# A change to a kernel

A Trainium2 kernel in raw Bass. Each change is traced through the code before it is run; then its result is given, and at the end why.

## The inputs

From the reference program:

~~~python
kernel_name = 'mk_early_fusion_embed_d1_tok_img1024_r4_a88a71'
~~~

The reference program's inputs, by name, type and shape:

~~~text
x: float32 [8, 64, 256, 4]
x_txt: int32 [8, 128]
L0_tok_Wq_w: float32 [64, 64]
L0_tok_Wq_b: float32 [64]
L0_tok_Wk_w: float32 [64, 64]
L0_tok_Wk_b: float32 [64]
L0_tok_Wv_w: float32 [64, 64]
L0_tok_Wv_b: float32 [64]
L0_tok_w_bias: float32 [256, 256]
L0_tok_out_w: float32 [256, 256]
L0_tok_out_b: float32 [256]
L0_tok_ln_g: float32 [256]
L0_tok_ln_b: float32 [256]
L0_tok_local_mask: bool [256, 256]
L0_txt_W_E: float32 [50257, 256]
L0_attn_Wq: float32 [256, 256]
L0_attn_bq: float32 [256]
L0_attn_Wk: float32 [256, 256]
L0_attn_bk: float32 [256]
L0_attn_Wv: float32 [256, 256]
L0_attn_bv: float32 [256]
L0_attn_Wo: float32 [256, 256]
L0_attn_bo: float32 [256]
L0_attn_emb_rel_k: float32 [1, 9, 16]
L0_attn_emb_rel_v: float32 [1, 9, 16]
L0_ffn_Wg: float32 [8, 256, 256]
L0_ffn_Wu: float32 [8, 256, 256]
L0_ffn_Wd: float32 [8, 256, 256]
L0_ffn_Wr: float32 [256, 8]
L0_ffn_temperature: float32 [1]
~~~

## The kernel

This version passes the check below. Parts that the changes do not touch are left out, as marked.

~~~python
from contextlib import ExitStack
import numpy as np
import concourse.bass as bass
from concourse import mybir
F32 = mybir.dt.float32
F32R = mybir.dt.float32r
BF16 = mybir.dt.bfloat16
I32 = mybir.dt.int32
U8 = mybir.dt.uint8
ALU = mybir.AluOpType
ACT = mybir.ActivationFunctionType
AX = mybir.AxisListType.X
# ... lines 13 to 16 left out
KT = E // P
HSLOTS = 4
TXT = 128
T = L + TXT
TT = T // P
IT = L // P
AH, AD = 16, 16
WIN = 4
NJ = 2 * WIN + 1
NE = 8
FI = 256
FT = FI // P
# ... lines 29 to 33 left out
BL = 64
# ... lines 35 to 37 left out
BT = P
WB = BT + 2 * WIN
ROWB = WB * AH
RJ = NJ * AH
HH = AH // KT
HJ = NJ * HH
BPITCH = BL * ROW + BL * AH
LEAD = 8192
BAND = LEAD + (T // BL) * BPITCH + 8192
PAD = WIN
TP = T + 2 * PAD
GRP = 4
PTS = 6
VC = AD + 1
EPS = 1e-5
ITEMS = AH * TT // 2
WINS = P // BL
N_LOADS = (6, 4, 10 + 3 + NJ)
N_ZERO = 6
# ... lines 57 to 63 stand in the diff
FILL_MAXIMA = [0, 1, 1] + [0, 0, 1] * 7
# ... lines 65 to 71 stand in the diff
CENTER = float(np.float32(1.0 / np.e))
class Signal:
    def __init__(self, sem, n, unit=1, first=0):
        self.sem, self.n, self.unit, self.first = sem, n, unit, first
    def at(self, b, k):
        return b * (self.n * self.unit) + k * self.unit + self.first
def fusion_block(nc, a, out):
    ctx = ExitStack()
    def sb(name, shape, dt=F32):
        return ctx.enter_context(nc.sbuf_tensor(name, shape, dt))
    def ps(name, shape, dt=F32):
        return ctx.enter_context(nc.psum_tensor(name, shape, dt))
    def sem(name):
        return ctx.enter_context(nc.semaphore(name))
    def sig(name, n, unit=1, first=0):
        return Signal(sem(name), n, unit, first)
    with ctx:
# ... lines 89 to 91 left out
        earlier = sb("earlier", [P, NE, NE])
# ... lines 93 to 108 left out
        rel_v = sb("rel_v", [HJ, HH, AD])
        wg_hi = sb("wg_hi", [P, NE, KT, FI], F32R)
        wg_lo = sb("wg_lo", [P, NE, KT, FI], F32R)
        wu_hi = sb("wu_hi", [P, NE, KT, FI], F32R)
        wu_lo = sb("wu_lo", [P, NE, KT, FI], F32R)
        w_d = sb("w_d", [P, NE, FT, E])
        w_r = sb("w_r", [P, KT, NE])
        wr_hi = sb("wr_hi", [P, KT, NE], F32R)
        wr_lo = sb("wr_lo", [P, KT, NE], F32R)
# ... lines 118 to 128 left out
        o_sb = sb("o_sb", [P, AH // GRP, T])
# ... lines 130 to 132 left out
        wgt = sb("wgt", [P, TT, NE])
# ... lines 134 to 141 left out
        one = sb("one", [P, 1])
# ... lines 143 to 145 left out
        def zone(start, *dims, rows=P):
            n = int(np.prod(dims))
            v = Z[0:rows, start:start + n]
            names = "abcd"[:len(dims)]
            if len(dims) > 1:
                v = v.rearrange(f"p ({' '.join(names)}) -> p {' '.join(names)}",
                                **{c: d for c, d in zip(names[1:], dims[1:])})
            return v
        p_t = zone(0, PTS, TT, TP)[:, :, :, PAD:PAD + T]
        ek, ekv = zone(0, IT, E), zone(512, IT, E)
        eq, dd, y_t = zone(1024, KT, L), zone(1536, KT, L), zone(2048, KT, L)
        xn = zone(4928, TT, E)
        xn_t = zone(5696, KT, T)
        qf, kf = zone(2304, KT, T), zone(3072, KT, T)
        rest = zone(4928, KT, T)
# ... lines 161 to 168 stand in the diff
        xn2 = zone(5600, TT, E)
        rt = [zone(6400 + 32 * i, TT, NE) for i in range(9)]
        rsum = zone(6700, TT)
        rpair = zone(6720, TT, NE, NE)
        rpair2 = zone(6920, TT, NE, NE)
        emb_k_rows = zone(7640, NJ)
        row_head, w_in = zone(7700, AH // KT), zone(6528, 2, KT, E)
        emb_v_rows, half_head = zone(7656, AD, rows=HJ), zone(7672, HH, rows=HJ)
        rel_log_b = Z[:, 4272:4272 + TT * RJ // 2].bitcast(BF16).rearrange("p (i r) -> p i r", i=TT)
        BAND_AT = ZF - TT * ROWB // 2
        band_t = Z[:, BAND_AT:ZF].bitcast(BF16).rearrange("p (i w h) -> p i w h", i=TT, h=AH)
        band_h = Z[:, 0:TT * ROWB // 2].bitcast(BF16).rearrange("p (i h w) -> p i h w", i=TT, h=AH)
        S = ps("S", [P, 8, 512])
        O, G, U = S[:, 3], S[:, 6], S[:, 7]
        D = S[:, 4:6]
# ... lines 184 to 212 left out
        hid_ready, hid_second = sig("hid_ready", 3), sig("hid_second", 2)
# ... lines 214 to 223 left out
        band_t_in, band_s_in = sig("band_t_in", 1, 16), sig("band_s_in", WINS, 16)
# ... lines 225 to 230 left out
        sc_add = sig("sc_add", WINS * ITEMS)
        exp_done = sig("exp_done", ITEMS)
        win_done = sig("win_done", WINS * AH // 2)
        pv_done = sig("pv_done", AH // GRP)
        o_copied = sig("o_copied", AH // GRP)
        win_out = sig("win_out", P // BS, 16)
        relw_in = sig("relw_in", 3, 16)
        rw_pe, rw_act = sig("rw_pe", 2), sig("rw_act", 2)
        ot_pe = sig("ot_pe", TT)
        or_pe = sig("or_pe", KT)
        att_dve = sig("att_dve", 2 * TT + 2 * KT)
        at_pe, at_act = sig("at_pe", 2), sig("at_act", 2)
# ... lines 243 to 251 left out
        gate_pe, up_pe = sig("gate_pe", NE * FT), sig("up_pe", NE * FT)
        silu_done = sig("silu_done", NE * FT)
        h_done = sig("h_done", NE * FT)
        down_pe = sig("down_pe", 2 * NE)
        acc_done = sig("acc_done", NE * TT, first=1)
# ... lines 257 to 260 left out
        for e in range(NE):
            parts_e = [("down", e, 0), ("down", e, 1)]
            n = FT * e + HSLOTS
            if n < FT * NE:
                parts_e += [("gate", n), ("up", n), ("gate", n + 1), ("up", n + 1)]
            units += parts_e
        after = {"up": "hidden", "down": "accumulate"}
# ... lines 268 to 270 left out
        def schedule(attention, ffn, more=True):
            left = list(units) if ffn else []
            steps = []
            late, owed = [], []
            seen = {"up": 0, "down": 0}
            def flush():
                while late:
                    steps.append(late.pop(0))
            def fill(n):
                for _ in range(min(n, len(left))):
                    unit = left.pop(0)
                    flush()
                    if owed and unit[0] == "down" and unit[2]:
                        steps.append(owed.pop())
                    steps.append(unit)
                    if unit[0] in after:
                        late.append((after[unit[0]],) + unit[1:])
                        seen[unit[0]] += 1
            if not attention:
                steps += [("residual",), ("turn_x2",), ("router",)]
                fill(3)
                steps += [("router_zone",), ("router_rank",), ("router_order",), ("router_pick",)]
# ... lines 293 to 298 stand in the diff
                if name not in LATE_STEPS or ffn:
                    steps.append((name,))
                fill(n)
                if name == "turn_norm" and not ffn:
                    steps.append(("prepare",))
            if not ffn:
                steps.append(("weights",))
            for n in range(ITEMS):
                steps.append(("maxima", n))
                if not ffn and n in WEIGHTS_MAXIMA:
                    steps.append(("more_weights", WEIGHTS_MAXIMA.index(n)))
                fill(FILL_MAXIMA[n])
                if n == ITEMS // 2 + 1:
                    flush()
                    steps.append(("negate", 0, dict(seen)))
                    owed.append(("negated", 0))
            flush()
            steps.append(("negate", 1, dict(seen)))
            owed[:] = [("negated", 1)]
            fill(FILL_NEGATE)
            flush()
            if more:
                steps.append(("fetch",))
            for n in range(ITEMS):
                steps.append(("attend", n, dict(seen)))
                if n == ITEMS - 1:
                    steps.append(("values", AH // GRP - 1, VALUE_TILES[0], dict(seen)))
                g, at = divmod(n - 7, 6)
                if g >= 0 and at < TT:
                    steps.append(("values", g, VALUE_TILES[at], dict(seen)))
                if n >= 9 and (n - 9) % 6 == 0:
                    steps.append(("copy", (n - 9) // 6))
                if not ffn and n in WEIGHTS_ATTEND:
                    steps.append(("more_weights", len(WEIGHTS_MAXIMA) + WEIGHTS_ATTEND.index(n)))
            if not ffn:
                steps.append(("weights_ready",))
# ... lines 335 to 344 stand in the diff
                assert order.index("router_pick") < order.index("accumulate")
                assert order.index("turn_x2") < order.index("gate")
            return steps
        LATE_STEPS = ("residual", "turn_x2", "router", "router_zone", "router_rank", "router_order", "router_pick",
                      "gate", "up", "down", "hidden", "accumulate", "store")
        def rounds(engine, parts):
            def do(step, b, f):
                part = parts.get(step[0])
                if part is not None:
                    part(f if step[0] in LATE_STEPS else b, *step[1:])
            for s in schedule(True, False):
                do(s, 0, None)
            with engine.Fori(1, NB - 1) as b:
                for s in schedule(True, True):
                    do(s, b, b - 1)
            for s in schedule(True, True, False):
                do(s, NB - 1, NB - 2)
            for s in schedule(False, True):
                do(s, None, NB - 1)
        def acc_of(parts):
            return TT * (parts // 2) + 2 * (parts % 2)
        def expert_half(n):
            return slice(n % 2 * NE // 2, (n % 2 + 1) * NE // 2)
        def later(b):
            return not isinstance(b, int) or b > 0
        block = ctx.enter_context(nc.Block())
        @block.sync
        def _(sp):
# ... lines 373 to 398 left out
            for j in range(NJ):
                groups[2].append((emb_v_rows[HH * j:HH * (j + 1)], dram(emb_v, j * AD, (0, HH), (1, AD))))
# ... lines 401 to 427 left out
            def mix_in(b):
                if not later(b):
                    load_x(b)
                    load(0)
                    bias_rows()
                    load(1)
                    order_rows()
                    load(2)
                    sp.wait_ge(zero_ready, 1)
                    zero = bands[:].rearrange("p i w h -> p (i w h)")
                    n, most = T * ROWB // P, 2 * TT * ROW
                    for at in range(0, n, most):
                        some = min(most, n - at)
                        sp.dma_start(dram(d_band_t, at, (n, P), (1, some)), zero.bitcast(BF16)[:, 0:some]
                                     ).then_inc(zeroed, 16)
                    sp.dma_start(d_zero.rearrange("r h t -> r (h t)"), zero.bitcast(BF16)[0:2, 0:AH * T]
                                 ).then_inc(zeroed, 16)
                    n = TT * ROW
                    rows, rest = (BAND // n, BAND % n) if BAND < P * n else (P, BAND - P * n)
                    sp.dma_start(dram(d_band_s, 0, (n, rows), (1, n)), zero[0:rows]).then_inc(zeroed, 16)
                    at, part = rows * n, rest // LAST_ROWS
                    sp.dma_start(dram(d_band_s, at, (part, LAST_ROWS), (1, part)), zero[0:LAST_ROWS, 0:part]
                                 ).then_inc(zeroed, 16)
                    for at in (0, BAND - LEAD):
                        sp.dma_start(dram(d_band_w, at, (LEAD // P, P), (1, LEAD // P)), zero[:, 0:LEAD // P]
                                     ).then_inc(zeroed, 16)
# ... lines 454 to 462 left out
            def project_rel(b):
                if not later(b):
# ... lines 465 to 480 left out
                for c in range(P // BT):
                    sp.dma_start(
                        dram(d_band_t, c * BT * ROWB, (ROWB + AH, BT), (P * ROWB, TT), (1, RJ)),
# ... lines 484 to 486 left out
                if later(b):
# ... lines 488 to 500 left out
                if not later(b):
# ... lines 502 to 509 left out
                if later(b):
# ... lines 511 to 524 left out
            def windows_back(b):
                sp.wait_ge(win_done.sem, win_done.at(b, WINS * AH // 2))
# ... lines 527 to 534 left out
                sp.wait_ge(pv_done.sem, pv_done.at(b, AH // GRP))
                for i in range(TT):
                    sp.dma_start(
                        rel_w[:, i].rearrange("p (j h) -> p j h", j=NJ),
                        dram(d_band_w, LEAD + (i * P) * (ROW + AH) - WIN * ROW + WIN * AH,
                             (ROW + AH, P), (ROW, NJ), (1, AH))).then_inc(relw_in.sem, 16)
            def store(f):
                sp.wait_ge(acc_done.sem, acc_done.at(f, NE * TT))
                sp.dma_start(out[f].rearrange("(i p) e -> p i e", p=P), out_st).then_inc(stored.sem, 16)
            rounds(sp, {"mix_in": mix_in, "fetch": fetch, "project_rel": project_rel,
                        "more_weights": more_weights, "negate": negate, "turn_weights": windows_back,
# ... lines 546 to 548 left out
        def _(pe):
            def turn(dst, src, rows=P):
                return pe.transpose(dst, src, ident[0:rows, 0:rows])
# ... lines 552 to 554 left out
                for ti in range(IT):
                    last = turn(S[:, si, ti * P:(ti + 1) * P],
                                Z[:, 1024 + ti * L + si * P:1024 + ti * L + (si + 1) * P])
                last.then_inc(ew_turned, 1)
            def mix_in(b):
                if not later(b):
                    pe.wait_ge(ones_ready, 1)
                    pe.wait_ge(bias_loaded, N_BIAS_ROWS * 16)
                    pe.wait_ge(ew_ready, 1)
                pe.wait_ge(x_loaded.sem, x_loaded.at(b, 1))
                for i in range(IT):
                    for h in range(H):
                        mm = pe.matmul(S[:, i, h * P:(h + 1) * P], x_in[:, i * P:(i + 1) * P, h],
                                       wkv[:], start=True, stop=True)
                    mm.then_inc(mix_pe.sem, 1)
                for h in range(H):
# ... lines 571 to 576 stand in the diff
                pe.wait_ge(mix_act.sem, mix_act.at(b, 2))
                for m in range(KT):
                    for i in range(IT):
                        mm = pe.matmul(O[:, m * L:(m + 1) * L], ek[:, i, m * P:(m + 1) * P],
                                       ew_t[:, i, :], start=(i == 0), stop=(i == IT - 1))
                mm.then_inc(mix_pe.sem, 1)
                pe.wait_ge(mix_dve.sem, mix_dve.at(b, 2))
                for m in range(KT):
                    for i in range(IT):
                        mm = pe.matmul(S[:, 0, m * L:(m + 1) * L], ekv[:, i, m * P:(m + 1) * P],
                                       ew_t[:, i, :], start=(i == 0), stop=(i == IT - 1))
                mm.then_inc(mix_pe.sem, 1)
            def mix_out(b):
                if not later(b):
                    pe.wait_ge(loaded[1], 16 * N_LOADS[1])
                    pe.wait_ge(resid_ready, H)
# ... lines 593 to 602 left out
            def turned(src, ready, steps, done, b, bank=0):
                pe.wait_ge(ready.sem, ready.at(b, steps))
# ... lines 605 to 608 left out
            def turn_norm(b):
                turned(xn, ln2, 3 * TT, xt_pe, b)
            banks = [S[:, 2], S[:, 0], S[:, 1], O]
            def project_qk(b):
                if not later(b):
# ... lines 614 to 621 left out
            def project_rel(b):
                for i, copied in enumerate((2, 2, 4)):
                    pe.wait_ge(proj_act.sem, proj_act.at(b, copied))
                    for m in range(KT):
                        mm = pe.matmul(banks[i][:, 0:RJ], qf[:, m, i * P:(i + 1) * P],
# ... lines 627 to 636 left out
            def maxima(b, n):
                if n == 0:
                    if not later(b):
# ... lines 640 to 651 left out
                for l, (h, i) in enumerate(tiles_of(n)):
# ... lines 653 to 655 left out
                    for c in range(P // BT):
                        rows = slice(c * BT, (c + 1) * BT)
# ... lines 658 to 660 left out
                        mm = pe.matmul(S[rows, bank, at + w0:at + w1], ident_b[rows, rows],
                                       band_h[rows, i, h, w0:w1],
# ... lines 663 to 696 left out
            def values(b, g, i, seen):
                if i != VALUE_TILES[-1]:
                    pe.wait_ge(exp_done.sem, exp_done.at(b, 6 * (g + 1) - (i == VALUE_TILES[0])))
                if i == VALUE_TILES[0]:
                    if g >= 2:
                        pe.wait_ge(o_copied.sem, o_copied.at(b, g - 1))
                    elif seen["up"]:
                        pe.wait_ge(h_done.sem, h_done.at(b - 1, seen["up"]))
                for l in range(GRP):
                    h = GRP * g + l
                    mm = pe.matmul(S[32 * l:32 * l + VC, 6 + g % 2, 0:T], v_one[:, i, h, :],
                                   p_t[:, h % PTS, i, :], start=(i == VALUE_TILES[0]), stop=(i == VALUE_TILES[-1]),
                                   skip_group_check=True)
                if i == VALUE_TILES[-1]:
                    mm.then_inc(pv_done.sem, 1)
            def turn_outputs(b):
                pe.wait_ge(o_copied.sem, o_copied.at(b, AH // GRP))
                for i in range(TT):
                    for g in range(AH // GRP):
                        last = turn(S[:, i, g * P:(g + 1) * P], o_sb[:, g, i * P:(i + 1) * P])
                    last.then_inc(ot_pe.sem, 1)
            def turn_attn(b):
                turned(attn, att_dve, 2 * TT, at_pe, b)
            def turn_weights(b):
                for g in range(KT):
                    pe.wait_ge(att_dve.sem, att_dve.at(b, 2 * TT + g + 1))
                    for i in range(TT):
# ... lines 724 to 733 stand in the diff
                pe.wait_ge(acc_done.sem, acc_done.at(b - 1, NE * TT))
                for i in range(TT):
                    dst = D[:, i // 2, (i % 2) * E:(i % 2 + 1) * E]
                    for k in range(KT):
                        mm = pe.matmul(dst, attn_t[:, k, i * P:(i + 1) * P], w_o[:, k, :],
                                       start=(k == 0), stop=(k == KT - 1))
                    mm.then_inc(wo_pe.sem, 1)
            def turn_x2(b):
                turned(xn2, ln3, 3 * TT, x2_pe, b, 6)
            def router(b):
                pe.wait_ge(x2_hi_done.sem, x2_hi_done.at(b, 2))
                pe.wait_ge(x2_lo_done.sem, x2_lo_done.at(b, 2))
                pe.wait_ge(res_ready.sem, res_ready.at(b, TT))
                for i in range(TT):
                    n = 0
                    for xs, ws in ((x2_hi, wr_hi), (x2_hi, wr_lo), (x2_lo, wr_hi)):
                        for k in range(KT):
                            mm = pe.matmul(S[:, 5, i * NE:(i + 1) * NE], xs[:, k, i * P:(i + 1) * P],
# ... lines 752 to 754 left out
            def hidden_tile(f, n, dst, hi, lo, done, free):
                e, m = n // FT, n % FT
# ... lines 757 to 764 left out
                mm.then_inc(done.sem, 1)
            def gate(f, n):
                hidden_tile(f, n, G, wg_hi, wg_lo, gate_pe, silu_done)
            def up(f, n):
                hidden_tile(f, n, U, wu_hi, wu_lo, up_pe, h_done)
            def down(f, e, part):
                if part == 0:
                    pe.wait_ge(h_done.sem, h_done.at(f, FT * (e + 1)))
                    if e == 0:
                        pe.wait_ge(r_act.sem, r_act.at(f, 1))
                if e:
                    pe.wait_ge(acc_done.sem, acc_done.at(f, acc_of(2 * e - 1 + part)))
                for i in ((0, 1), (2,))[part]:
                    for m in range(FT):
                        mm = pe.matmul(D[:, i // 2, (i % 2) * E:(i % 2 + 1) * E],
                                       hT[:, (FT * e + m) % HSLOTS, i * P:(i + 1) * P], w_d[:, e, m, :],
# ... lines 781 to 787 stand in the diff
                        "residual": residual, "turn_x2": turn_x2, "router": router, "gate": gate,
                        "up": up, "down": down})
        @block.scalar
        def _(act):
            act.wait_ge(wb_masked, 1)
            nc.scalar.activation(zone(1024, IT, L), zone(0, IT, L), ACT.Exp).then_inc(ew_exp, 1)
            act.wait_ge(ew_turned, IT)
            nc.scalar.activation(ew_t[:], S[:, 0:IT, 0:L], ACT.Copy).then_inc(ew_ready, 1)
            def mix_in(b):
                for i in range(IT):
                    act.wait_ge(mix_pe.sem, mix_pe.at(b, i + 1))
                    nc.scalar.activation(ek[:, i].rearrange("p (h d) -> p h d", h=H),
                                         S[:, i].rearrange("p (h c) -> p h c", h=H)[:, :, 0:F],
                                         ACT.Exp).then_inc(mix_act.sem, 1)
                act.wait_ge(mix_pe.sem, mix_pe.at(b, 3))
                nc.scalar.activation(eq, S[:, 2].rearrange("p (m t) -> p m t", m=KT), ACT.Exp,
                                     scale=-1.0).then_inc(mix_act.sem, 1)
            def prepare(b):
# ... lines 806 to 808 left out
            def turn_norm(b):
# ... lines 810 to 813 left out
            def project_qk(b):
                if not later(b):
# ... lines 816 to 826 left out
            def project_rel(b):
                for i in range(TT):
                    act.wait_ge(proj_pe.sem, proj_pe.at(b, 5 + i))
                    nc.scalar.activation(rel_log[:, i], banks[i][:, 0:RJ], ACT.Copy
# ... lines 831 to 842 left out
            def negate(b, half, seen):
# ... lines 844 to 846 left out
                elif later(b):
# ... lines 848 to 850 left out
            def attend(b, n, seen):
                act.wait_ge(sc_add.sem, sc_add.at(b, WINS * (n + 1)))
                (h, i), (h2, _) = tiles_of(n)
                if h >= PTS and n % 3 == 0:
                    act.wait_ge(pv_done.sem, pv_done.at(b, (h - PTS) // GRP + 1))
                    act.wait_ge(win_done.sem, win_done.at(b, WINS * ((h - PTS) // 2 + 1)))
# ... lines 857 to 860 left out
            def copy(b, g):
                act.wait_ge(pv_done.sem, pv_done.at(b, g + 1))
                nc.scalar.activation(o_sb[:, g], S[:, 6 + g % 2, 0:T], ACT.Copy).then_inc(o_copied.sem, 1)
            def turn_weights(b):
                for g in range(KT):
                    act.wait_ge(rw_pe.sem, rw_pe.at(b, g + 1))
                    nc.scalar.activation(rwt[:, g], REL_BANKS[g][0:HJ, 0:T], ACT.Copy).then_inc(rw_act.sem, 1)
            def turn_attn(b):
                for k in range(KT):
                    act.wait_ge(at_pe.sem, at_pe.at(b, k + 1))
                    nc.scalar.activation(attn_t[:, k], S[:, k, 0:T], ACT.Copy).then_inc(at_act.sem, 1)
            def turn_x2(b):
                for k in range(KT):
                    act.wait_ge(x2_pe.sem, x2_pe.at(b, k + 1))
                    nc.scalar.activation(x2_hi[:, k], S[:, 6 + k, 0:T], ACT.Copy).then_inc(x2_hi_done.sem, 1)
            def router(b):
                act.wait_ge(r_pe.sem, r_pe.at(b, 1))
                act.wait_ge(stored.sem, stored.at(b - 1, 1))
                nc.scalar.activation(rt[0], S[:, 5, 0:TT * NE].rearrange("p (i e) -> p i e", i=TT),
                                     ACT.Exp, scale=neg_temp[:]).then_inc(r_act.sem, 1)
                act.wait_ge(r_dve.sem, r_dve.at(b, R_DIST))
                nc.scalar.activation(rt[4], rt[3], ACT.Exp, scale=-1.0 / 0.1).then_inc(r_act.sem, 1)
                nc.scalar.activation(rt[5], rt[3], ACT.Exp, scale=-1.0 / 0.3).then_inc(r_act.sem, 1)
            def gate(f, n):
                act.wait_ge(gate_pe.sem, gate_pe.at(f, n + 1))
# ... lines 886 to 892 stand in the diff
        @block.vector
        def _(dve):
            for part in (wkv, wq_t, resid, x_in):
                dve.memset(part[F:P], 0.0).then_inc(rows_zero, 1)
            dve.wait_ge(rows_zero, 4)
            dve.memset(x_in[F:F + 1], 1.0).then_inc(ones_ready, 1)
            dve.memset(bands[:], 0.0).then_inc(zero_ready, 1)
            dve.memset(spare[:, 2:3], 0.0).then_inc(stored.sem, 16)
            dve.memset(spare[:, 3:4], 0.0).then_inc(acc_done.sem, 1)
            dve.wait_ge(loaded[0], 16 * N_LOADS[0])
            dve.tensor_copy(zone(1024, IT, L), Z[:, 512:640].bitcast(U8).rearrange("p (i s) -> p i s", i=IT)
                            ).then_inc(mask_float, 1)
            dve.wait_ge(mask_float, 1)
            dve.tensor_tensor(zone(0, IT, L), zone(0, IT, L), zone(1024, IT, L), ALU.mult
                              ).then_inc(wb_masked, 1)
# ... lines 908 to 923 left out
            def mix_in(b):
                for i in range(IT):
                    dve.wait_ge(mix_act.sem, mix_act.at(b, i + 1))
                    dve.tensor_tensor(ekv[:, i].rearrange("p (h d) -> p h d", h=H),
                                      ek[:, i].rearrange("p (h d) -> p h d", h=H),
                                      S[:, i].rearrange("p (h c) -> p h c", h=H)[:, :, F:2 * F],
                                      ALU.mult).then_inc(mix_dve.sem, 1)
            def mix_sums(b):
                dve.wait_ge(mix_act.sem, mix_act.at(b, 3))
                dve.wait_ge(mix_pe.sem, mix_pe.at(b, 4))
                dve.scalar_tensor_tensor(dd.rearrange("p m t -> p (m t)"), eq.rearrange("p m t -> p (m t)"),
                                         1.0, O[:, 0:KT * L], ALU.add, ALU.mult).then_inc(mix_dve.sem, 1)
# ... lines 936 to 943 left out
            def mix_out(b):
                dve.wait_ge(mix_pe.sem, mix_pe.at(b, 7))
                stats(b, mix_dve, 5, mixed, IT)
            def mix_norm(b):
                norm(b, mix_dve, mix_root, mixed, lambda i: hid[:, i], IT)
                if not later(b):
# ... lines 950 to 953 left out
                dve.tensor_tensor(hid[:, 1], hid[:, 1], ln_b[:], ALU.add).then_inc(hid_second.sem, 1)
            def prepare(b):
                dve.wait_ge(loaded[2], 16 * N_LOADS[2])
                dve.tensor_tensor(row_head, head_of_rel[:, 0:AH // KT], head_of_rel[:, AH // KT:AH], ALU.add
# ... lines 958 to 970 left out
                dve.tensor_tensor(half_head, head_of_rel[0:HJ, 0:HH], head_of_rel[0:HJ, HH:AH], ALU.add
                                  ).then_inc(half_mask, 1)
                dve.wait_ge(half_mask, 1)
                dve.tensor_tensor(rel_v[:], emb_v_rows.unsqueeze(1).broadcast_to([HJ, HH, AD]),
                                  half_head.unsqueeze(2).broadcast_to([HJ, HH, AD]), ALU.mult
# ... lines 976 to 987 left out
            def turn_norm(b):
                norm(b, ln2, ln2_root, lambda i: hid[:, i], lambda i: xn[:, i], TT)
            banks = [O, S[:, 2], S[:, 0]]
            def project_qk(b):
# ... lines 992 to 1001 left out
            def project_v(b):
                for i in range(TT):
                    dve.wait_ge(proj_pe.sem, proj_pe.at(b, 8 + i))
                    dve.tensor_tensor(v_one[:, i, :, 0:AD],
                                      banks[i][:, 0:E].rearrange("p (h d) -> p h d", h=AH),
                                      bv_all[:].rearrange("p (h d) -> p h d", h=AH), ALU.add
# ... lines 1008 to 1023 left out
            def attend(b, n, seen):
                if n == 0:
                    dve.wait_ge(band_s_in.sem, band_s_in.at(b, WINS))
                dve.wait_ge(sc_pe.sem, sc_pe.at(b, n + 1))
                (h, i), (h2, _) = tiles_of(n)
                for c in range(P // BL):
                    rows = slice(c * BL, (c + 1) * BL)
                    at = 2 * (n % 3) * 512 + PAD + i * P + c * BL - WIN
                    win = bass.AP(tensor=S, offset=S[rows].offset + at,
                                  ap=[[S[rows].ap[0][0], BL], [512 if h2 > h else 512 + P, 2], [1, WD_]])
                    band = (bands[rows, i, :, h:h + 2].rearrange("p w h -> p h w") if h2 > h
                            else bands[rows, 0:2, :, h])
                    dve.tensor_tensor(win, win, band, ALU.add).then_inc(sc_add.sem, 1)
            def turn_outputs(b):
                dve.wait_ge(win_done.sem, win_done.at(b, WINS * 6))
                for i in range(TT):
                    dve.wait_ge(ot_pe.sem, ot_pe.at(b, i + 1))
                    heads = S[:, i].rearrange("p (h d) -> p h d", h=AH)
                    dve.reciprocal(rden[:, i], heads[:, :, AD]).then_inc(att_dve.sem, 1)
                    dve.wait_ge(att_dve.sem, att_dve.at(b, 2 * i + 1))
                    dve.tensor_tensor(attn[:, i].rearrange("p (h d) -> p h d", h=AH), heads[:, :, 0:AD],
                                      rden[:, i].unsqueeze(2).broadcast_to([P, AH, AD]), ALU.mult
                                      ).then_inc(att_dve.sem, 1)
            def turn_weights(b):
                dve.wait_ge(relw_in.sem, relw_in.at(b, TT))
                by_j = rel_w.rearrange("p i (j h) -> p i j h", j=NJ)
                for g in range(KT):
                    heads = slice(g * HH, (g + 1) * HH)
                    dve.tensor_tensor(rel_p[:, :, g].rearrange("p i (j h) -> p i j h", j=NJ), by_j[:, :, :, heads],
                                      rden[:, :, heads].unsqueeze(2).broadcast_to([P, TT, NJ, HH]), ALU.mult
                                      ).then_inc(att_dve.sem, 1)
            def rel_values(b):
# ... lines 1056 to 1062 stand in the diff
                    dve.wait_ge(wo_pe.sem, wo_pe.at(b, max(i + 1, 2)))
                    src = D[:, i // 2, (i % 2) * E:(i % 2 + 1) * E]
                    dve.tensor_tensor(res[:, i], src, hid[:, i], ALU.add).then_inc(res_ready.sem, 1)
                dve.wait_ge(res_ready.sem, res_ready.at(b, TT))
                stats(b, ln3, 0, lambda i: res[:, i], TT)
            def turn_x2(b):
                norm(b, ln3, ln3_root, lambda i: res[:, i], lambda i: xn2[:, i], TT)
                for k in range(KT):
                    dve.wait_ge(x2_hi_done.sem, x2_hi_done.at(b, k + 1))
                    dve.tensor_tensor(x2_lo[:, k], S[:, 6 + k, 0:T], x2_hi[:, k].bitcast(F32), ALU.subtract
                                      ).then_inc(x2_lo_done.sem, 1)
            def stepper(b, k):
                def step(ins):
                    k[0] += 1
                    ins.then_inc(r_dve.sem, 1)
                    dve.wait_ge(r_dve.sem, r_dve.at(b, k[0]))
                return step
            ex, inh, zone_, dist, w, fb, rank, fbw = rt[0:8]
            def router(b):
# ... lines 1082 to 1084 left out
                step(dve.tensor_scalar(inh, ex, 1.0, None, ALU.add))
# ... lines 1086 to 1091 left out
            def each(x):
                return x.unsqueeze(2).broadcast_to([P, TT, NE])
            def router_zone(b):
# ... lines 1095 to 1097 left out
                step(dve.tensor_reduce(rsum, w, AX, ALU.add))
                step(dve.tensor_scalar(rsum, rsum, 1e-8, None, ALU.is_lt))
            def router_rank(b):
                step = stepper(b, [R_DIST + 5])
                other = fb.unsqueeze(2).broadcast_to([P, TT, NE, NE])
                own = fb.unsqueeze(3).broadcast_to([P, TT, NE, NE])
                low = earlier[:].unsqueeze(1).broadcast_to([P, TT, NE, NE])
                step(dve.tensor_tensor(rpair, other, own, ALU.is_equal))
                step(dve.tensor_tensor(rpair, rpair, low, ALU.mult))
            def router_order(b):
                step = stepper(b, [R_DIST + 7])
                other = fb.unsqueeze(2).broadcast_to([P, TT, NE, NE])
                own = fb.unsqueeze(3).broadcast_to([P, TT, NE, NE])
                step(dve.tensor_tensor(rpair2, other, own, ALU.is_gt))
                step(dve.tensor_tensor(rpair, rpair, rpair2, ALU.add))
                step(dve.tensor_reduce(rank, rpair, AX, ALU.add))
            def router_pick(b):
# ... lines 1115 to 1117 left out
                step(dve.tensor_reduce(rt[8][:, :, 0], fbw, AX, ALU.add))
# ... lines 1119 to 1123 left out
                step(dve.tensor_reduce(rt[8][:, :, 1], w, AX, ALU.add))
# ... lines 1125 to 1128 left out
            def hidden(f, n):
                dve.wait_ge(silu_done.sem, silu_done.at(f, n + 1))
                dve.wait_ge(up_pe.sem, up_pe.at(f, n + 1))
                if n >= HSLOTS:
                    dve.wait_ge(down_pe.sem, down_pe.at(f, 2 * ((n - HSLOTS) // FT + 1)))
                dve.tensor_tensor(hT[:, n % HSLOTS], silu[:], U[:, 0:T], ALU.mult).then_inc(h_done.sem, 1)
            def accumulate(f, e, part):
                dve.wait_ge(down_pe.sem, down_pe.at(f, 2 * e + part + 1))
                if e and part == 0:
                    dve.wait_ge(acc_done.sem, acc_done.at(f, TT * e))
                last = e == NE - 1
                if last and part == 0 and not (isinstance(f, int) and f == NB - 1):
                    dve.wait_ge(win_done.sem, win_done.at(f + 1, WINS * 6))
                    dve.wait_ge(pv_done.sem, pv_done.at(f + 1, AH // GRP))
                for i in ((0, 1), (2,))[part]:
# ... lines 1144 to 1150 stand in the diff
                         "turn_weights": turn_weights, "rel_values": rel_values, "residual": residual,
                         "turn_x2": turn_x2, "router": router, "router_zone": router_zone,
                         "router_rank": router_rank, "router_order": router_order, "router_pick": router_pick,
                         "hidden": hidden, "accumulate": accumulate})
        @block.gpsimd
        def _(pool):
            for n, (dst, value) in enumerate(((one, 1.0), (eps, EPS), (neg_half, -0.5),
                                              (root_e, float(E) ** 0.5))):
                nc.gpsimd.memset(dst[:], value).then_inc(pool_consts, 1)
            nc.gpsimd.memset(v_one[:], 1.0).then_inc(pool_consts, 1)
            pool.wait_ge(pool_consts, 5)
            def root(b, stats, steps, done, tiles):
                pool.wait_ge(stats.sem, stats.at(b, steps))
                nc.gpsimd.tensor_tensor(rstd[:, 0:tiles], mv[:, 0:tiles, 1], eps[:].broadcast_to([P, tiles]),
                                        ALU.add).then_inc(done.sem, 1)
# ... lines 1166 to 1169 left out
            def mix_in(b):
                pool.wait_ge(idx_loaded.sem, idx_loaded.at(b, 1))
                if later(b):
                    pool.wait_ge(hid_ready.sem, hid_ready.at(b - 1, 3))
                nc.gpsimd.tensor_tensor(spare[:, 1:2], one[:], one[:], ALU.mult)
                pool.indirect_dma_start(txt_row[:], None, a["L0_txt_W_E"],
                                        bass.IndirectOffsetOnAxis(ap=txt_idx[:, 0:1], axis=0)
                                        ).then_inc(txt_loaded.sem, 16)
            def mix_sums(b):
                pool.wait_ge(txt_loaded.sem, txt_loaded.at(b, 1))
                if later(b):
# ... lines 1181 to 1183 left out
                if not later(b):
# ... lines 1185 to 1190 left out
            def mix_out(b):
                root(b, mix_dve, 5 + 2 * IT, mix_root, IT)
            def mix_norm(b):
                if not later(b):
# ... lines 1195 to 1198 left out
                nc.gpsimd.tensor_tensor(hid[:, 0], hid[:, 0], ln_b[:], ALU.add).then_inc(hid_ready.sem, 1)
            def norm_stats(b):
                root(b, ln2, 2 * TT, ln2_root, TT)
            def project_rel(b):
                if not later(b):
                    pool.wait_ge(loaded[2], 16 * N_LOADS[2])
                pool.wait_ge(ln2.sem, ln2.at(b, 3 * TT))
                nc.gpsimd.tensor_tensor(hid[:], hid[:], bo_all[:].unsqueeze(1).broadcast_to([P, TT, E]),
                                        ALU.add).then_inc(hid_bo.sem, 1)
            def weights(b):
                for n in range(4):
# ... lines 1210 to 1212 left out
                    nc.gpsimd.tensor_tensor(hi[:, half], w_d[:, half], one[:].unsqueeze(2).unsqueeze(3).broadcast_to(
                        [P, NE // 2, KT, FI]), ALU.mult).then_inc(gu_high, 1)
# ... lines 1215 to 1218 left out
            def attend(b, n, seen):
# ... lines 1220 to 1223 left out
                if n == 2 and not later(b):
                    for m, at in enumerate((0, PAD + T)):
                        pads = bass.AP(tensor=Z, offset=at, ap=[[ZF, P], [TP, PTS * TT], [1, PAD]])
                        nc.gpsimd.memset(pads, 0.0).then_inc(pool_consts, 1)
                    pool.wait_ge(pool_consts, 10)
                for c in range(P // BL):
                    rows = slice(c * BL, (c + 1) * BL)
                    if c or pair:
                        pool.wait_ge(win_done.sem, win_done.at(b, WINS * pair + c))
                    else:
                        pool.wait_ge(hid_bo.sem, hid_bo.at(b, 1))
                    slot = 2 * pair % PTS
                    win = bass.AP(tensor=Z, offset=Z[rows].offset + slot * TT * TP + PAD + c * BL - WIN,
                                  ap=[[Z[rows].ap[0][0], BL], [TT * TP, 2], [TP + P, TT], [1, WD_]])
                    nc.gpsimd.tensor_tensor(
                        bands[rows, :, :, 2 * pair:2 * pair + 2].rearrange("p i w h -> p h i w"), win,
                        one[rows].unsqueeze(2).unsqueeze(3).broadcast_to([BL, 2, TT, WD_]), ALU.mult
# ... lines 1241 to 1247 stand in the diff
          "L0_tok_ln_g", "L0_tok_ln_b", "L0_txt_W_E", "L0_attn_Wq", "L0_attn_bq", "L0_attn_Wk", "L0_attn_bk",
          "L0_attn_Wv", "L0_attn_bv", "L0_attn_Wo", "L0_attn_bo", "L0_attn_emb_rel_k", "L0_attn_emb_rel_v",
          "L0_ffn_Wg", "L0_ffn_Wu", "L0_ffn_Wd", "L0_ffn_Wr", "L0_ffn_temperature"]
def kernel(**inputs):
    import concourse.bacc as bacc
    from concourse.bass_utils import run_bass_kernel_spmd
    data = {n: np.ascontiguousarray(inputs[n]) for n in _NAMES}
    data["tok_wk_t"] = np.ascontiguousarray(np.asarray(inputs["L0_tok_Wk_w"]).T)
    data["tok_wv_t"] = np.ascontiguousarray(np.asarray(inputs["L0_tok_Wv_w"]).T)
    data["tok_wq_t"] = np.ascontiguousarray(np.asarray(inputs["L0_tok_Wq_w"]).T)
    data["txt_t"] = np.ascontiguousarray(inputs["x_txt"]).reshape(NB, TXT, 1)
    data["mask"] = np.ascontiguousarray(inputs["L0_tok_local_mask"])
    row = np.arange(P)
    data["ident"] = np.eye(P, dtype=np.float32)
    data["head_of_row"] = (row[:, None, None] // AD + (P // AD) * np.arange(KT)[None, :, None]
                           == np.arange(AH)[None, None, :]).astype(np.float32)
    data["head_of_rel"] = (row[:, None] % AH == np.arange(AH)[None, :]).astype(np.float32)
    data["earlier"] = np.broadcast_to((np.arange(NE)[None, :] < np.arange(NE)[:, None]).astype(np.float32),
                                      (P, NE, NE)).copy()
# ... lines 1267 to 1275 left out
~~~

## The check

Each version is built for the chip and then run in the instruction-level simulator with its race detector on. The run must end, and the outputs must be finite and agree with the reference within bounds. A version can fail by a data race, a semaphore race, a deadlock, NaN or inf, wrong values, a read of memory that it has not written, or a refusal by the build. The simulator fills memory that was never written with NaN and refuses most reads of bytes that still belong to an earlier tile.

## Change 1, to the kernel above

~~~diff
--- before.py
+++ after.py
@@ -57,7 +57,7 @@
 LAST_ROWS = 8
 N_CONSTS = 11
 N_BIAS_ROWS = 3
-FILL_MIX = [("residual", 0), ("mix_in", 0), ("turn_x2", 0), ("mix_sums", 0), ("router", 1),
+FILL_MIX = [("residual", 0), ("mix_sums", 0), ("turn_x2", 0), ("router", 1),
             ("mix_out", 0), ("router_zone", 1), ("mix_norm", 1), ("norm_stats", 3), ("turn_norm", 1),
             ("router_rank", 1), ("router_order", 0), ("router_pick", 2), ("project_qk", 0),
             ("project_rel", 2), ("project_v", 13)]
@@ -65,7 +65,7 @@
 WEIGHTS_MAXIMA, WEIGHTS_ATTEND = (10, 18), (2, 12)
 VALUE_TILES = (2, 0, 1)
 FILL_NEGATE = 3
-FILL_OUT = [("turn_outputs", 3), ("turn_attn", 6), ("turn_weights", 1), ("rel_values", 1)]
+FILL_OUT = [("turn_outputs", 3), ("turn_attn", 6), ("turn_weights", 2), ("mix_next", 0), ("rel_values", 0)]
 R_DIST = 4
 ZONE_LO = float(np.float32(0.5 - np.log(4.0 / 3.0)))
 ZONE_HI = 0.5
@@ -161,8 +161,8 @@
         rel_log = zone(3840, TT, RJ)
         parts = [Z[:, at:at + KT * T // 2].bitcast(BF16).rearrange("p (m t) -> p m t", m=KT)
                  for at in range(0, 6 * KT * T // 2, KT * T // 2)]
-        rel_w, rel_p = zone(0, TT, RJ), zone(1280, TT, KT, HJ)
-        rwt = zone(512, KT, T, rows=HJ)
+        rel_w, rel_p = zone(2560, TT, RJ), zone(3008, TT, KT, HJ)
+        rwt = zone(3456, KT, T, rows=HJ)
         out_st = zone(6400, TT, E)
         attn, rden = zone(5568, TT, E), zone(6336, TT, AH)
         attn_t = zone(4800, KT, T)
@@ -293,6 +293,8 @@
                 fill(len(left))
                 flush()
                 return steps + [("store",)]
+            if not ffn:
+                steps.append(("mix_in",))
             for name, n in FILL_MIX:
                 if name == "mix_norm":
                     flush()
@@ -335,10 +337,13 @@
             last = AH // GRP - 1
             steps += [("values", last, i, dict(seen)) for i in VALUE_TILES[1:]] + [("copy", last)]
             for name, n in FILL_OUT:
+                if name == "mix_next":
+                    fill(len(left))
+                    flush()
+                    if not more:
+                        continue
                 steps.append((name,))
                 fill(n)
-            fill(len(left))
-            flush()
             if ffn:
                 steps.append(("store",))
                 order = [s[0] for s in steps]
@@ -571,6 +576,10 @@
                     mm = pe.matmul(S[F * (h % 2):F * (h % 2) + F, 2, (h // 2) * L:(h // 2 + 1) * L],
                                    wq_t[:], x_in[:, :, h], start=True, stop=True)
                 mm.then_inc(mix_pe.sem, 1)
+            def mix_next(b):
+                pe.wait_ge(at_act.sem, at_act.at(b, KT))
+                pe.wait_ge(rw_act.sem, rw_act.at(b, KT))
+                mix_in(b + 1)
             def mix_sums(b):
                 if not later(b):
                     pe.wait_ge(psum_clear, 1)
@@ -724,10 +733,14 @@
                         last = turn(REL_BANKS[g][0:HJ, i * P:(i + 1) * P], rel_p[:, i, g])
                     last.then_inc(rw_pe.sem, 1)
             def rel_values(b):
-                pe.wait_ge(at_act.sem, at_act.at(b, KT))
+                if later(b):
+                    pe.wait_ge(silu_done.sem, silu_done.at(b - 1, NE * FT))
+                    pe.wait_ge(h_done.sem, h_done.at(b - 1, NE * FT))
+                else:
+                    pe.wait_ge(o_copied.sem, o_copied.at(b, AH // GRP))
                 for g in range(KT):
                     pe.wait_ge(rw_act.sem, rw_act.at(b, g + 1))
-                    pe.matmul(S[:, g, 0:T], rel_v[:].rearrange("p h d -> p (h d)"), rwt[:, g],
+                    pe.matmul(S[:, 6 + g, 0:T], rel_v[:].rearrange("p h d -> p (h d)"), rwt[:, g],
                               start=True, stop=True).then_inc(or_pe.sem, 1)
             def residual(b):
                 pe.wait_ge(att_dve.sem, att_dve.at(b, 2 * TT + 2 * KT))
@@ -781,7 +794,7 @@
                                        start=(m == 0), stop=(m == FT - 1))
                 mm.then_inc(down_pe.sem, 1)
             rounds(pe, {"mix_in": mix_in, "mix_sums": mix_sums, "mix_out": mix_out,
-                        "turn_norm": turn_norm, "project_qk": project_qk, "project_rel": project_rel,
+                        "mix_next": mix_next, "turn_norm": turn_norm, "project_qk": project_qk, "project_rel": project_rel,
                         "project_v": project_v, "maxima": maxima, "weights_ready": weights_ready, "negate": negate,
                         "negated": negated, "attend": attend, "values": values, "turn_weights": turn_weights,
                         "turn_outputs": turn_outputs, "rel_values": rel_values, "turn_attn": turn_attn,
@@ -886,7 +899,11 @@
                 if n:
                     act.wait_ge(h_done.sem, h_done.at(f, n))
                 nc.scalar.activation(silu[:], G[:, 0:T], ACT.Silu).then_inc(silu_done.sem, 1)
-            rounds(act, {"mix_in": mix_in, "prepare": prepare, "turn_norm": turn_norm,
+            def mix_next(b):
+                act.wait_ge(win_done.sem, win_done.at(b, WINS * AH // 2))
+                act.wait_ge(pv_done.sem, pv_done.at(b, AH // GRP))
+                mix_in(b + 1)
+            rounds(act, {"mix_in": mix_in, "mix_next": mix_next, "prepare": prepare, "turn_norm": turn_norm,
                          "project_qk": project_qk, "project_rel": project_rel, "maxima": maxima,
                          "negate": negate, "attend": attend, "copy": copy, "turn_weights": turn_weights,
                          "turn_attn": turn_attn, "turn_x2": turn_x2, "router": router, "gate": gate})
@@ -1056,7 +1073,7 @@
                 for k in range(KT):
                     dve.wait_ge(at_act.sem, at_act.at(b, k + 1))
                     dve.wait_ge(or_pe.sem, or_pe.at(b, k + 1))
-                    dve.tensor_tensor(attn_t[:, k], S[:, k, 0:T], attn_t[:, k], ALU.add).then_inc(att_dve.sem, 1)
+                    dve.tensor_tensor(attn_t[:, k], S[:, 6 + k, 0:T], attn_t[:, k], ALU.add).then_inc(att_dve.sem, 1)
             def residual(b):
                 dve.wait_ge(hid_bo.sem, hid_bo.at(b, 1))
                 for i in range(TT):
@@ -1144,7 +1161,9 @@
                     dve.scalar_tensor_tensor((out_st if last else res)[:, i], D[:, i // 2, (i % 2) * E:(i % 2 + 1) * E],
                                              wgt[:, i, e:e + 1], res[:, i], ALU.mult, ALU.add
                                              ).then_inc(acc_done.sem, 1)
-            rounds(dve, {"mix_in": mix_in, "mix_sums": mix_sums, "mix_out": mix_out, "mix_norm": mix_norm,
+            def mix_next(b):
+                mix_in(b + 1)
+            rounds(dve, {"mix_in": mix_in, "mix_next": mix_next, "mix_sums": mix_sums, "mix_out": mix_out, "mix_norm": mix_norm,
                          "prepare": prepare, "norm_stats": norm_stats, "turn_norm": turn_norm,
                          "project_qk": project_qk, "project_v": project_v, "maxima": maxima,
                          "negate": negate, "attend": attend, "turn_outputs": turn_outputs,
@@ -1241,7 +1260,10 @@
                     ).then_inc(win_done.sem, 1)
             def residual(b):
                 root(b, ln3, 2 * TT, ln3_root, TT)
-            rounds(pool, {"mix_in": mix_in, "mix_sums": mix_sums, "mix_out": mix_out,
+            def mix_next(b):
+                pool.wait_ge(win_done.sem, win_done.at(b, WINS * AH // 2))
+                mix_in(b + 1)
+            rounds(pool, {"mix_in": mix_in, "mix_next": mix_next, "mix_sums": mix_sums, "mix_out": mix_out,
                           "mix_norm": mix_norm, "norm_stats": norm_stats, "project_rel": project_rel,
                           "weights": weights, "attend": attend, "residual": residual})
 _NAMES = ["x", "L0_tok_w_bias", "L0_tok_Wk_b", "L0_tok_Wv_b", "L0_tok_Wq_b", "L0_tok_out_w", "L0_tok_out_b",
~~~

### Trace

**Step 1. The diff in order.**
- FILL_MIX: `mix_in` is removed, and `mix_sums` goes before `turn_x2`.
- FILL_OUT: `turn_weights` fill goes 1 to 2, then `mix_next` 0, then `rel_values` 0.
- Zones: `rel_w` 0→2560, `rel_p` 1280→3008, `rwt` 512→3456.
- schedule: an explicit `mix_in` only when `not ffn`; at `mix_next`, `fill(len(left))`, flush, and `continue` if not `more`.
- PE: `mix_next` waits on `at_act`, `rw_act`, then `mix_in(b + 1)`. `rel_values` moves from banks 0,1 to 6,7 with new waits.
- ACT: `mix_next` waits on `win_done`, `pv_done`.
- DVE: `rel_values` reads banks 6,7; a bare `mix_next`.
- Pool: `mix_next` waits on `win_done`.

**Step 2. Does each block get exactly one mix_in?** Round 0 is schedule(True, False): `mix_in(0)` first, `mix_next(0)` = `mix_in(1)` at the tail. The loop runs b = 1..NB-2 with no leading `mix_in`; its tail runs `mix_in(b+1)`, so 2..NB-1. Round NB-1 has `more=False`, so `if not more: continue` skips it, but only after the fill and flush, so its FFN units are all emitted. The final schedule(False, True) returns before FILL_MIX. Counts per block are unchanged: `mix_pe` 3, `mix_act` 3, `mix_dve` 2. With a loop register, `later(b + 1)` is true, and `at(b + 1, k)` is the kind of expression already formed by `f + 1`. SP has no `mix_next`, and its `mix_in` body is wholly under `if not later(b)`, so nothing is lost there.

**Step 3. Are the inputs of mix_in(b+1) there?** PE waits `x_loaded.at(b + 1, 1)`; Pool waits `idx_loaded.at(b + 1, 1)`. Both come from SP's loads for the next block, whose step `("fetch",)` is emitted under `if more:` before the attends. The body of fetch is left out; the call sites place it earlier in the same round. Pool's `hid_ready.at(b - 1, 3)` becomes block b's, finished long before; so `txt_row` is rewritten only after block b used it. `x_in` is read next by mix_out(b+1), before the next fetch.

**Step 4. Zone sizes.** With L = 256, E = 256, T = 384, TP = 392, RJ = 144, HJ = 72: ek 0–512, ekv 512–1024, eq 1024–1536, dd 1536–2048, y_t 2048–2560. New rel_w 2560–2992, rel_p 3008–3440, rwt 3456–4224. attn_t is 4800–5568, attn 5568–6336, rden 6336–6384. Nothing of the three crosses another or the mix zones. p_t covers 0–7056, so it overlaps both old and new places.

**Step 5. Can rel_w, rel_p, rwt overwrite live p_t?** `windows_back` waits `win_done.at(b, WINS * AH // 2)` and `pv_done.at(b, AH // GRP)` before loading rel_w. DVE writes rel_p after `relw_in`; ACT writes rwt after `rw_pe`. All readers of p_t have finished in each case.

**Step 6. Who overwrites them next?** qf (2304–3072) and kf (3072–3840) come from project_qk(b+1), and rel_log (3840–4272) from project_rel. Those writers consume projection results. PE executed rel_values(b), reading rwt, earlier in its queue, and matmuls complete in program order; so a `proj_pe` count covers rwt's reads. rel_w and rel_p were consumed before `rw_pe`, which led to rwt. Closed as far as the printed waits go; parts of project_qk are left out.

**Step 7. Does mix_next's ACT write race p_t?** ek at 0–512 was in p_t slot 0. ACT waits the full `win_done` and `pv_done`, so Pool and PE have finished reading. DVE's ekv is bare, yet each trip waits `mix_act.at(b, i + 1)`, which follows ACT's waits. eq follows on ACT. The early results must live until mix_sums(b+1): between lie rel_values, store, residual. They touch 3456+, 4800+, 6400+ and separate tensors only. This closes on the zone numbers of step 4.

**Step 8. PSUM banks 0–2.** Turn_outputs put three tiles in banks 0,1,2, read by DVE; `turned(attn, att_dve, 2 * TT, ...)` made PE wait for all six increments. Turn_attn then used banks 0,1, read by ACT, closed by `at_act.at(b, KT)`. REL_BANKS is left out, but its only shown reader is ACT, and `rw_act.at(b, KT)` covers it whether it names 2, 3 or others. So `mix_in(b + 1)` may write 0,1,2, and mix_sums may write O. The page on PSUM warns that readers and writers collide per bank × quadrant; ACT and DVE both read bank i, but DVE waits for ACT's `mix_act` on each.

**Step 9. Banks 6 and 7 in rel_values.** Earlier users include values (read by ACT's copy), G (Silu on ACT), U (hidden on DVE). In round 0 PE waits `o_copied` in full. In later rounds it waits `silu_done.at(b - 1, NE * FT)` = 16 and `h_done` = 16; all sixteen gate/up units have been emitted once `fill(len(left))` has run before `mix_next`, so the counts are reachable. o_copied was already waited for in turn_outputs on the same PE queue. The next writer, turn_x2 at bank 6, follows PE residual's `att_dve.at(b, 2 * TT + 2 * KT)`, which counts DVE's reads of `S[:, 6 + k, 0:T]`. The output is 384 fp32 columns, within one bank.

**Step 10. DVE in-place add.** attn_t is ready by `at_act`, the product by `or_pe`. Removing PE's `at_act` wait from rel_values loses nothing: DVE has its own, and the banks are no longer shared. The add takes one PSUM tensor and one SBUF tensor, legal for the Vector engine.

**Step 11. Deadlock?** All engines follow one step order, so a cycle needs a wait on a later step or waits that form a cycle inside one step. In mix_next the chain is PE → ACT → DVE, with no return. PE's waits name turn_attn and turn_weights, both earlier. The last accumulate waits `win_done.at(f + 1, WINS * 6)` and `pv_done`, from attends and values already passed. PE's rel_values waits on emitted FFN units (in round 0 on `o_copied`) and on `rw_act`, all from earlier steps. No cycle appears.

**Step 12. mix_sums before turn_x2.** PE mix_sums uses bank 3 and bank 0; neither residual (4,5) nor turn_x2 (6,7) uses them. DVE's mix_sums writes dd, y_t; xn2 is at 5600–6368. mv and rstd for ln3 must survive to turn_x2, and stats for the mixer run only in mix_out, after it. Pool's mix_sums guard for hid is left out under `if later(b)`; residual(b-1), the reader of hid, still precedes it in the order, so such a guard stays reachable.

**Step 13. Pads of p_t.** They are zeroed only in round 0, and zones write over them in later rounds. Pool reads them as out-of-range queries; their band entries have addresses distinct from those rel_w loads for valid queries. The moved zones put finite data there, ordered before the next attends.

**Step 14. Weighing.** No fault was found. The riskiest new access is ACT's early exp into ek at Z 0–512 while attention has just used p_t; it is closed by `act.wait_ge(pv_done.sem, ...)` and the matching `win_done` wait, with banks 0–2 closed by PE's `at_act` and `rw_act`. The residual doubt is in left-out guards of fetch and mix_sums. The forecast is a pass.

Verdict before the run: it passes the check (chance of passing: 86 in 100).

### Result

The version passed the check. It also gave the right result on a Trainium2 chip.

## Why change 1 passed

A near version failed with a data race:

~~~text
RaceCondition: Serialization hazard (Pool instruction with Q7 core 0 reading SBUF partitions 64-79 then Pool instruction with Q7 core 4 reading SBUF partitions 64-79): the earlier instruction is Pool instruction #49 and engine Pool is only synchronized with Pool instructions through #48 when the current instruction issues; two Q7 cores both reading, or both writing, the same 16 SBUF partitions at the same time can corrupt data and hang the Pool engine (seen on trn2 hardware). Make the Pool engine wait for the earlier instruction's completion before it issues the current one.
Earlier instruction:
[cut]
~~~

From that version to this one:

~~~diff
--- before.py
+++ after.py
@@ -1262,4 +1262,5 @@
                 root(b, ln3, 2 * TT, ln3_root, TT)
             def mix_next(b):
+                pool.wait_ge(win_done.sem, win_done.at(b, WINS * AH // 2))
                 mix_in(b + 1)
             rounds(pool, {"mix_in": mix_in, "mix_next": mix_next, "mix_sums": mix_sums, "mix_out": mix_out,
~~~

The fragile place is Pool's neighbour list. This change puts `mix_in(b + 1)` at the tail of the round, so its first compute instruction, `nc.gpsimd.tensor_tensor(spare[:, 1:2], one[:], one[:], ALU.mult)`, comes next on Pool after the last `attend` window copy. That copy, with c = 1, works on `rows` 64 to 127, so core 0 reads partitions 64-79. The `spare` instruction starts at partition 0, so core 4 reads 64-79.

The message states the rule: two cores both reading, or both writing, the same 16 partitions must not overlap, and Pool must wait for the earlier instruction. `mix_in` waits on `idx_loaded` and on `hid_ready` of block b, and neither covers the last copy.

`pool.wait_ge(win_done.sem, win_done.at(b, WINS * AH // 2))` does: it asks for all 2 * 8 = 16 copies. The near version lacked exactly this line and raced, with Pool "only synchronized" through #48 while #49 was outstanding. The pair is likely the last copy and the `spare` multiply, since the message names cores and partitions but not source lines.

Before the change, `residual` was Pool's next step. Its `root` waits on `ln3`, which follows DVE's `relw_in` wait, and SP's loads behind that wait for the full `win_done`.

The trace in hindsight. The forecast was right, but its reasons miss the main risk. Step 14 calls ACT's `ek` write the riskiest access; steps 7 and 8 close it and banks 0 to 2 soundly. No step asks which Q7 cores the last window copy and the `spare` multiply use, and step 1 merely lists Pool's `win_done` wait.

Recounted, the zone bounds in step 4 and the counts 3, 3, 2 and 16 hold. Step 3's fetch and `mix_out` reads rest on left-out lines, as do parts of step 6, the guards in step 12 and the addresses in step 13. The passing run speaks for these doubts, without proving each reason.

To carry over. When a step is moved on the Pool queue, compare the start partitions of the instructions that become neighbours.
